# A change to a kernel

A Trainium2 kernel in raw Bass. Each change is traced through the code before it is run; then its result is given, and at the end why.

## The inputs

The reference program's inputs, by name, type and shape:

~~~text
L0_attn_x: float32 [16, 256, 256]
L0_attn_w_q: float32 [256, 256]
L0_attn_b_q: float32 [256]
L0_attn_w_k: float32 [256, 256]
L0_attn_b_k: float32 [256]
L0_attn_w_v: float32 [256, 256]
L0_attn_b_v: float32 [256]
L0_attn_w_g: float32 [256, 256]
L0_attn_b_g: float32 [256]
L0_attn_w_o: float32 [256, 256]
L0_attn_b_o: float32 [256]
L0_attn_gn_weight: float32 [256]
L0_attn_gn_bias: float32 [256]
L0_ffn_router_w: float32 [8, 256]
L0_ffn_gate_up_proj: float32 [8, 256, 1024]
L0_ffn_down_proj: float32 [8, 512, 256]
L0_ffn_shared_gate_w: float32 [256, 512]
L0_ffn_shared_up_w: float32 [256, 512]
L0_ffn_shared_down_w: float32 [512, 256]
~~~

## The kernel

This version passes the check below. Parts that the changes do not touch are left out, as marked.

~~~python
from contextlib import ExitStack
import numpy as np
import concourse.bass as bass
from concourse import mybir
F32 = mybir.dt.float32
F32R = mybir.dt.float32r
I32 = mybir.dt.int32
ALU = mybir.AluOpType
ACT = mybir.ActivationFunctionType
X = mybir.AxisListType.X
P = 128
SEQS, SEQ, D = 16, 256, 256
HEADS = 8
HD = D // HEADS
HALF = HD // 2
PAIRS = SEQS // 2
TOK = 2 * SEQ
TILES = TOK // P
NTILE = SEQS * SEQ // P
KT = D // P
EXPERTS, FF = 8, 512
FT = FF // P
# ... lines 23 to 25 left out
ROWS = 5
# ... lines 27 to 31 left out
N_IN = 8
ROUTE = 13
PASSES = ((0, 0), (0, 1), (1, 0))
def build(nc, x, w_q, b_q, w_k, b_k, w_v, b_v, w_g, b_g, w_o, b_o, gn_w, gn_b, router_w,
          gate_up, down, sh_gate, sh_up, sh_down, x_t, rotation, squares, token_seats, free_seats, out):
    ctx = ExitStack()
    with ctx:
        def scratch(name, shape, dt=F32):
            return nc.dram_tensor(name, shape, dt, kind="Internal").ap()
        def f32(ap):
            return ap.bitcast(F32)
        def tensors(stack):
            return lambda name, shape, dt=F32: stack.enter_context(nc.sbuf_tensor(name, shape, dt))
        xz_d = scratch("xz_d", [TOKENS + 1, 2 * D])
        seat_d = scratch("seat_d", [SEATS, SEAT], I32)
        sb = tensors(ctx)
        ident = sb("ident", [P, P])
        causal = sb("causal", [P, P])
        before = sb("before", [P, P])
# ... lines 51 to 66 left out
        wsd = sb("wsd", [P, FT, D])
        with ExitStack() as gates:
            gateT = tensors(gates)("gateT", [P, 2, KT, TOK])
# ... lines 70 to 85 left out
        rest = sb("rest", [P, 2 * TOK - 2 * EARLY * (EXPERTS - 1) - 5 * SLOTS - 8 * EXPERTS])
# ... lines 87 to 104 left out
        places = ExitStack()
        with places:
            p_sb = tensors(places)
            wsgu = p_sb("wsgu", [P, 2, 2, KT, FF], F32R)
            x_res = p_sb("x_res", [P, TILES, D])
            x1T = p_sb("x1T", [P, 2, KT, TOK], F32R)
            x1 = p_sb("x1", [P, TILES, D])
            wqk = p_sb("wqk", [P, 2, 2, KT, D], F32R)
            wvg = p_sb("wvg", [P, 2, KT, 2 * D], F32R)
            turned = p_sb("turned", [P, 2, 2, TOK])
# ... lines 115 to 131 stand in the diff
        w_gu_hi = sb("w_gu_hi", [P, EXPERTS, KT, 2 * FF], F32R)
        first = ExitStack()
# ... lines 134 to 140 stand in the diff
            raw_gu = e_sb("raw_gu", [P, 2, KT, FF])
        sb = tensors(ctx)
        xsT = sb("xsT", [P, 2, KT, P], F32R)
        e_act = sb("e_act", [P, FF])
        eh = sb("eh", [P, FF])
        ehT = sb("ehT", [P, FT, P])
        of = sb("of", [P, OUTS, D])
        with ExitStack() as early:
            e_sb = tensors(early)
# ... lines 150 to 157 stand in the diff
        mv2 = sb("mv2", [P, 2, 2])
        ln2_e = sb("ln2_e", [P, 2])
        ln2_r = sb("ln2_r", [P, 2])
        zs = sb("zs", [P, TILES, D])
        var = sb("var", [P, TILES * HEADS])
        var_e = sb("var_e", [P, TILES * HEADS])
        rstd = sb("rstd", [P, TILES * HEADS])
        stats = sb("stats", [P, TILES, 6])
# ... lines 166 to 170 left out
        duo = [ctx.enter_context(nc.psum_tensor(f"duo{i}", [P, 2, 512], F32)) for i in range(4)]
        def sim_duo(a, j):
            return (duo[0], duo[1], duo[3])[j % 3] if a == PAIRS - 1 else duo[j % 2]
        def sim_ring(a):
            return 3 if a == PAIRS - 1 else 2
        def q_k_bank(t, s):
            if t == 0:
                return duo[3 - s // 2][:, s % 2, :]
            if t == 2:
                return duo[2 + s // 2][:, s % 2, :]
            return duo[3][:, s % 2, :]
        def gate_bank(t, k):
            return duo[2][:, 1, :] if t == 1 else duo[1][:, k, :]
        def x1_duo(f):
            return duo[3] if f == PAIRS - 1 else duo[2]
        def xT_of(t):
            return x1T if t == 1 else xT
        def new(name):
            return ctx.enter_context(nc.semaphore(name))
        class sig:
# ... lines 191 to 194 left out
            r_in = new("r_in")
# ... lines 196 to 201 left out
            w_lo = new("w_lo")
# ... lines 203 to 232 left out
            o_ps = new("o_ps")
# ... lines 234 to 237 left out
            lnr_ok = new("lnr_ok")
            nm_ok = new("nm_ok")
            nmr_ok = new("nmr_ok")
            x1_ok = new("x1_ok")
            x1_out = new("x1_out")
            x1T_ps = new("x1T_ps")
            x1T_hi = new("x1T_hi")
            x1T_lo = new("x1T_lo")
# ... lines 246 to 251 stand in the diff
            lg_ok = new("lg_ok")
            dn_ps = new("dn_ps")
            zs_ok = new("zs_ok")
            zs_out = new("zs_out")
            zero_ok = new("zero_ok")
            zrow_out = new("zrow_out")
            free_out = new("free_out")
            route = new("route")
# ... lines 260 to 289 left out
            seat_in = [new(f"seat_in{i}") for i in range(TURNS)]
            xz_in = [new(f"xz_in{i}") for i in range(ROWS)]
            out_done = new("out_done")
        def at(value):
            return max(value, 0)
        def has(i):
            return 0 <= i < PAIRS
        def x1_of(p):
# ... lines 298 to 303 stand in the diff
            return dram.rearrange("(t q p) d -> t p q d", q=q, p=P)[t]
        def seat_wait(eng, s):
            eng.wait_ge(sig.seat_in[s % TURNS], 16 * (s // TURNS + 1))
        def rows_wait(eng, s):
            eng.wait_ge(sig.xz_in[s % ROWS], 16 * (s // ROWS + 1))
        def one(t):
            return slice(t, t + 1) if isinstance(t, int) else bass.ds(t, 1)
# ... lines 311 to 318 left out
        def _(sp):
# ... lines 320 to 339 left out
            sp.dma_start(wsd[:, :, :], sh_down.rearrange("(k p) n -> p k n", p=P)).then_inc(sig.r_in, 16)
            sp.dma_start(before[:, :], squares[:, 2 * P:3 * P]).then_inc(sig.r_in, 16)
            sp.dma_start(ones[:, :], squares[:, 3 * P:4 * P]).then_inc(sig.r_in, 16)
            sp.dma_start(priority[:, :], squares[:, 4 * P:4 * P + EXPERTS]).then_inc(sig.r_in, 16)
            sp.dma_start(slot_no[:, :], squares[:, 4 * P + EXPERTS:4 * P + EXPERTS + SLOTS]).then_inc(sig.r_in, 16)
            o = 4 * P + EXPERTS + SLOTS
            sp.dma_start(region[:, :], squares[:, o:o + EXPERTS]).then_inc(sig.r_in, 16)
            sp.dma_start(start[:, TILES, :], squares[:, o:o + EXPERTS]).then_inc(sig.r_in, 16)
            sp.dma_start(seats[:, :, :], token_seats.rearrange("p (t c) -> p t c", c=SEAT)).then_inc(sig.r_in, 16)
            sp.dma_start(seat_d, free_seats).then_inc(sig.free_out, 16)
            def gate_up_in(e):
# ... lines 351 to 357 stand in the diff
                    sp.dma_start(x_in[:, :, :], x_t[t + 1].rearrange("p (k n) -> p k n", k=KT)).then_inc(sig.xin, 16)
                if has(t - 2):
                    sp.wait_ge(sig.x1_ok, TILES * (t - 1))
                    if has(t - 1):
                        sp.dma_start(x_res[:, :, :], tile_rows(x, t - 1, TILES)).then_inc(sig.xres_in, 16)
                    sp.dma_start(tile_rows(xz_d[0:TOKENS, 0:D], t - 2, TILES), x1_of(t - 2)[:, :, :])\
                        .then_inc(sig.x1_out, 16)
                if t == PAIRS - 1:
                    sp.wait_ge(sig.g_ps, KT * PAIRS)
                    gate_up_in(0)
                    gate_up_in(1)
                    sp.wait_ge(sig.turned_ok, 2 * PAIRS)
                    gate_up_in(3)
# ... lines 371 to 376 stand in the diff
                    down_in(4)
                    sums_out(t - 3)
                    sp.wait_ge(sig.x1_out, 16 * PAIRS)
                    down_in(7)
                if has(t - 2) and t < PAIRS:
                    sums_out(t - 2)
            def sums_out(p):
# ... lines 384 to 398 left out
            sp.wait_ge(sig.gu_ps, 2 * FT * PAIRS)
# ... lines 400 to 410 left out
        def _(act):
# ... lines 412 to 419 left out
            def x_hi(t):
                for k in range(KT):
# ... lines 422 to 425 left out
                    nc.scalar.activation(xT_of(t)[:, 0, k, :], x_in[:, k, :], ACT.Copy).then_inc(sig.xT_hi, 1)
            x_hi(0)
            act.wait_ge(sig.wqk_in, 16 * 2)
            for g in range(2):
                cols = slice(P * g, P * (g + 1))
                nc.scalar.activation(wqk[:, :, 0, :, cols], raw_qk[:, :, :, cols], ACT.Copy).then_inc(sig.w_hi, 1)
            act.wait_ge(sig.wg_in, 16)
            nc.scalar.activation(wvg[:, 0, :, D:2 * D], raw_vg[:, :, D:2 * D], ACT.Copy).then_inc(sig.w_hi, 1)
            act.wait_ge(sig.center, 5)
            nc.scalar.activation(wvg[:, 0, :, 0:D], raw_vg[:, :, 0:D], ACT.Copy).then_inc(sig.w_hi, 1)
            def off_diagonal(a, j):
                act.wait_ge(sig.s_ps, 8 * a + j + 1)
                act.wait_ge(sig.av_ps, at(4 * a + j // 2 - 1))
                nc.scalar.activation(sims[:, j % 4, :, 1, :], sim_duo(a, j)[:, :, P:2 * P], ACT.Copy)\
                    .then_inc(sig.s_off, 1)
            def ret_copy(a, g):
                act.wait_ge(sig.av_ps, 4 * a + 2 * g + 2)
                act.wait_ge(sig.var_ok, 2 * a)
                nc.scalar.activation(retT[:, g, :], duo[2][:, g, :], ACT.Copy).then_inc(sig.retT_ok, 1)
            def squared(a):
                for i in range(2):
                    act.wait_ge(sig.rn_ps, a + 1)
                    nc.scalar.activation(retT[:, i, :], duo[3][:, i, :], ACT.Square, scale=float(HD) ** -0.5)\
                        .then_inc(sig.sq_ok, 1)
            def x1_hi(f):
                for k in range(KT):
                    act.wait_ge(sig.x1T_ps, f + 1)
                    act.wait_ge(sig.gu_ps, 2 * FT * f)
# ... lines 454 to 457 left out
                    nc.scalar.activation(x1T[:, 0, k, :], x1_duo(f)[:, k, :], ACT.Copy).then_inc(sig.x1T_hi, 1)
            def gate_act(t, parts=range(KT)):
                for k in parts:
                    act.wait_ge(sig.bias_in, 16 * 2)
                    act.wait_ge(sig.g_ps, KT * t + k + 1)
                    act.wait_ge(sig.yT_ok, at(KT * (t - 1)))
                    nc.scalar.activation(gateT[:, t % 2, k, :], gate_bank(t, k), ACT.Silu, bias=bias_g[:, k:k + 1])\
                        .then_inc(sig.gate_ok, 1)
            def logits_copy(f):
                act.wait_ge(sig.lgT_ps, f + 1)
                act.wait_ge(sig.lg_ps, f)
                nc.scalar.activation(lgT[:, :], x1_duo(f)[0:2 * EXPERTS, 0, :], ACT.Copy).then_inc(sig.lgT_ok, 1)
# ... lines 470 to 476 stand in the diff
                    act.wait_ge(sig.yT_ps, a + 1)
                    act.wait_ge(sig.o_ps, 2 * a)
                    nc.scalar.activation(yT[:, k, :], duo[3][:, k, :], ACT.Identity, bias=norm_b[:, k:k + 1],
                                         scale=norm_w[:, k:k + 1]).then_inc(sig.yT_n, 1)
            def y_top(a):
                for k in range(KT):
                    act.wait_ge(sig.yT_ok, KT * a + k + 1)
                    nc.scalar.activation(yT_hi[:, k, :], yT[:, k, :], ACT.Copy).then_inc(sig.yT_top, 1)
# ... lines 485 to 493 left out
            def expert_hi(e):
                act.wait_ge(sig.egu_in[e], 16)
                if e < 2:
                    act.wait_ge(sig.g_ps, KT * PAIRS)
                    act.wait_ge(sig.xT_lo, KT * PAIRS)
                elif e < 4:
                    act.wait_ge(sig.av_ps, 4 * PAIRS)
                elif e == 4:
# ... lines 502 to 507 stand in the diff
                nc.scalar.activation(wsgu[:, :, 0, :, :], raw_gu[:, :, :, :], ACT.Copy).then_inc(sig.w_hi, 1)
                nc.scalar.activation(wr[:, :, 0, :], raw_r[:, :, :], ACT.Copy).then_inc(sig.w_hi, 1)
                act.wait_ge(sig.c_in, 16 * 4)
                act.wait_ge(sig.w_lo, 4)
                nc.scalar.activation(wo_s[:, 0, :, :], wo[:, :, :], ACT.Copy).then_inc(sig.w_hi, 1)
            x_hi(1)
            gate_act(0)
            later_weights_hi()
            for t in range(1, PAIRS + 2):
# ... lines 517 to 530 left out
                if has(f):
                    x1_hi(f)
                    if t in (2, PAIRS):
                        squared(a)
                    if t == PAIRS:
                        expert_hi(0)
                if has(t):
                    gate_act(t, [0] if t == 1 else range(KT))
                if has(f):
                    logits_copy(f)
                    if t == PAIRS:
# ... lines 542 to 547 stand in the diff
                    for j in range(2):
                        off_diagonal(t, j)
                    gate_act(t, [1])
                    for j in range(2, 6):
                        off_diagonal(t, j)
                    ret_copy(t, 0)
                    x_hi(t + 1)
                    for j in range(6, 8):
                        off_diagonal(t, j)
# ... lines 557 to 580 stand in the diff
            def rows_hi(s):
                if is_slot(s):
                    act.wait_ge(sig.xsT_ps, at(s + 1))
                    act.wait_ge(sig.eg_ps, at(2 * s))
                    nc.scalar.activation(xsT[:, 0, :, :], duo[3][:, 0, 0:D].rearrange("p (k n) -> p k n", k=KT),
                                         ACT.Copy).then_inc(sig.xsT_hi, 1)
            rows_hi(0)
            for s in range(SLOTS):
# ... lines 589 to 591 left out
                nc.scalar.activation(e_act[:, :], duo[s % 2][:, 0, :], ACT.Silu, scale=f32(seat[:, s, :])[:, 2:3])\
# ... lines 593 to 597 left out
                nc.scalar.activation(ehT[:, :, :], duo[2][:, 0, :].rearrange("p (f n) -> p f n", f=FT), ACT.Copy)\
                    .then_inc(sig.ehT_ok, 1)
        @block.gpsimd
        def _(pool):
# ... lines 602 to 613 left out
            def second_x_lo():
                for k in range(KT):
                    pool.wait_ge(sig.xT_hi, KT + k + 1)
                    nc.gpsimd.tensor_tensor(xT_of(1)[:, 1, k, :], x_in[:, k, :], f32(xT_of(1)[:, 0, k, :]), ALU.subtract)\
# ... lines 618 to 632 left out
            def norm_scales(f):
                pool.wait_ge(sig.mv_ok, TILES * (f + 1))
                nc.gpsimd.tensor_scalar(ln_e[:, :], mv[:, :, 1], EPS, None, ALU.add).then_inc(sig.lne_ok, 1)
                nc.gpsimd.tensor_tensor(nm[:, :], mv[:, :, 0], minus_one[:, :], ALU.mult).then_inc(sig.nm_ok, 1)
# ... lines 637 to 642 left out
                nc.gpsimd.tensor_tensor(nmr[:, :], nm[:, :], ln_r[:, :], ALU.mult).then_inc(sig.nmr_ok, 1)
            def expert_rest(e, n):
                pool.wait_ge(sig.ew_hi, n)
                nc.gpsimd.tensor_tensor(w_gu[:, e, :, :].bitcast(F32R), w_gu[:, e, :, :], f32(w_gu_hi[:, e, :, :]),
                                        ALU.subtract).then_inc(sig.ew_lo2, 1)
            def seat_scores(p):
                pool.wait_ge(sig.scat, 16 * TILES * p)
                pool.wait_ge(sig.free_out, 16)
                pool.wait_ge(sig.r_in, 16 * N_IN)
# ... lines 652 to 671 left out
            for t in range(PAIRS + 2):
# ... lines 673 to 677 left out
                    if t == 0:
                        second_x_lo()
                    turn(t, 1)
                if has(a):
                    group_rstd(a)
                    residual(a)
                if t == PAIRS:
                    norm_scales(a)
# ... lines 686 to 692 stand in the diff
            def gather(s):
                if s >= ROWS:
                    pool.wait_ge(sig.sum_ok, s - ROWS + 1)
                if s == ROWS - 1:
                    pool.wait_ge(sig.lg_ps, PAIRS)
                if s == EARLY:
                    pool.wait_ge(sig.zs_out, 16 * PAIRS)
                seat_wait(pool, s)
                known = xz_d[0:TOKENS - TOK, :] if s < EARLY else xz_d
# ... lines 702 to 737 left out
        def _(dve):
            def x_lo(t):
                for k in range(KT):
                    dve.wait_ge(sig.xT_hi, KT * t + k + 1)
                    nc.vector.tensor_tensor(xT_of(t)[:, 1, k, :], x_in[:, k, :], f32(xT_of(t)[:, 0, k, :]), ALU.subtract)\
                        .then_inc(sig.xT_lo, 1)
            def products(t, s):
# ... lines 745 to 748 left out
                for f, to in enumerate((turned, cross)):
                    last = nc.vector.scalar_tensor_tensor(
                        out=to[:, g, side, :].rearrange("p (b n) -> p b n", b=2),
                        in0=q_k_bank(t, s).rearrange("p (b n) -> p b n", b=2),
                        scalar=bias_qk[:, side, g:g + 1],
                        in1=over(rot[:, 4 * side + 2 * g + f, :], 2), op0=ALU.add, op1=ALU.mult)
                last.then_inc(sig.prod_ok, 1)
            def swap(t, g):
                dve.wait_ge(sig.prod_ok, 4 * t + 2 * g + 2)
                dve.wait_ge(sig.turned_ok, at(2 * (t - 1) + g + 1))
                nc.vector.stream_shuffle(swapped[:, g, :, :], cross[:, g, :, :],
                                         [(i + HALF) % HD for i in range(HD)]).then_inc(sig.swap_ok, 1)
            def masked(a, quad):
                for j in range(2 * quad, 2 * quad + 2):
                    dve.wait_ge(sig.s_off, 8 * a + j + 1)
                    dve.wait_ge(sig.av_ps, at(4 * a + j // 2 - 1))
                    src = sim_duo(a, j)[:, :, :].rearrange("p h (b q) -> p h b q", q=P)[:, :, 0:3:2, :]
                    mask = bass.AP(causal[:, :].tensor, 0, [[P, P], [0, 2], [0, 2], [1, P]])
                    nc.vector.tensor_tensor(sims[:, j % 4, :, 0::2, :], src, mask, ALU.mult).then_inc(sig.s_diag, 1)
            def v_biased(t):
                for i in range(2):
                    dve.wait_ge(sig.v_ps, 2 * t + i + 1)
                    dve.wait_ge(sig.av_ps, 4 * t)
                    nc.vector.tensor_tensor(v[:, 2 * i:2 * i + 2, :], duo[0][:, i, :].rearrange("p (q n) -> p q n", q=2),
                                            over(bias_v[:, :], 2), ALU.add).then_inc(sig.v_ok, 1)
            def x1_lo(f):
                for k in range(KT):
                    dve.wait_ge(sig.x1T_hi, KT * f + k + 1)
                    nc.vector.tensor_tensor(x1T[:, 1, k, :], x1_duo(f)[:, k, :], f32(x1T[:, 0, k, :]), ALU.subtract)\
# ... lines 778 to 785 left out
            def group_norm(a):
                if a == 0:
                    dve.wait_ge(sig.zrow_out, 16)
                for i in range(2):
                    dve.wait_ge(sig.rstd_ok, 2 * a + i + 1)
                    dve.wait_ge(sig.yT_ps, a)
                    nc.vector.tensor_tensor(
                        y[:, 2 * i:2 * i + 2, :].rearrange("p q (h d) -> p (q h) d", d=HD),
                        duo[3][:, i, :].rearrange("p (h d) -> p h d", d=HD),
                        each(rstd[:, 16 * i:16 * i + 16], HD), ALU.mult)\
                        .then_inc(sig.rn_ok, 1)
            def gated(a):
                for k in range(KT):
                    dve.wait_ge(sig.yT_n, KT * a + k + 1)
                    dve.wait_ge(sig.gate_ok, KT * a + k + 1)
                    nc.vector.tensor_tensor(yT[:, k, :], yT[:, k, :], gateT[:, a % 2, k, :], ALU.mult)\
                        .then_inc(sig.yT_ok, 1)
            def y_rest(a):
                for k in range(KT):
                    dve.wait_ge(sig.yT_top, KT * (a - 1) + k + 1)
                    nc.vector.tensor_tensor(yT_lo[:, k, :], yT[:, k, :], f32(yT_hi[:, k, :]), ALU.subtract)\
                        .then_inc(sig.yT_rest, 1)
            def shared_product(f, j):
# ... lines 809 to 816 stand in the diff
                dve.wait_ge(sig.zs_out, 16 * p)
                nc.vector.tensor_tensor(
                    zs[:, 2 * i:2 * i + 2, :], duo[2][:, i, :].rearrange("p (q n) -> p q n", q=2),
                    x1_of(p)[:, 2 * i:2 * i + 2, :], ALU.add)\
                    .then_inc(sig.zs_ok, 1)
            def output_sum(a, halves=range(2)):
                for i in halves:
                    dve.wait_ge(sig.o_ps, 2 * a + i + 1)
                    dve.wait_ge(sig.xb_ok, a + 1)
                    nc.vector.tensor_tensor(
                        x_res[:, 2 * i:2 * i + 2, :], duo[3][:, i, :].rearrange("p (q n) -> p q n", q=2),
# ... lines 828 to 838 left out
            def expert_lo(e, n):
                dve.wait_ge(sig.ew_hi, n)
                nc.vector.tensor_tensor(w_gu[:, e, :, :].bitcast(F32R), w_gu[:, e, :, :], f32(w_gu_hi[:, e, :, :]),
                                        ALU.subtract).then_inc(sig.ew_lo, 1)
            def shared_weights_lo():
                dve.wait_ge(sig.w_hi, 5)
                nc.vector.tensor_tensor(wsgu[:, :, 1, :, :], raw_gu[:, :, :, :], f32(wsgu[:, :, 0, :, :]), ALU.subtract)\
                    .then_inc(sig.w_lo, 1)
            def later_weights_lo():
                dve.wait_ge(sig.w_hi, 7)
                nc.vector.tensor_tensor(wr[:, :, 1, :], raw_r[:, :, :], f32(wr[:, :, 0, :]), ALU.subtract)\
                    .then_inc(sig.w_lo, 1)
                nc.vector.tensor_tensor(wo_s[:, 1, :, :], wo[:, :, :], f32(wo_s[:, 0, :, :]), ALU.subtract)\
                    .then_inc(sig.w_lo, 1)
# ... lines 853 to 862 stand in the diff
                nc.vector.tensor_scalar(count_up[:, :], count[:, :], float(add), None, ALU.add).then_inc(sig.plan, 1)
                dve.wait_ge(sig.plan, first_ + 2)
                nc.vector.tensor_scalar(slots_i[:, :], count_up[:, :], 7, None, ALU.logical_shift_right)\
                    .then_inc(sig.plan, 1)
                dve.wait_ge(sig.plan, first_ + 3)
                nc.vector.tensor_copy(slots_f[:, :], slots_i[:, :]).then_inc(sig.plan, 1)
                dve.wait_ge(sig.plan, first_ + 4)
            def plan_early():
# ... lines 871 to 875 left out
                nc.vector.tensor_scalar(skip[:, :], slots_f[:, :], -float(P), float(TOKENS), ALU.mult, ALU.add)\
# ... lines 877 to 881 left out
                nc.vector.tensor_tensor(skipped[:, :, :], passed[:, :, :], over(skip[:, 0:EXPERTS - 1], EARLY), ALU.mult)\
# ... lines 883 to 887 left out
                nc.vector.scalar_tensor_tensor(out=slot_row[:, 0:EARLY], in0=slot_no[:, 0:EARLY], scalar=float(P),
                                               in1=slot_r[:, 0:EARLY], op0=ALU.mult, op1=ALU.add).then_inc(sig.plan, 1)
# ... lines 890 to 892 left out
            def plan_counts():
# ... lines 894 to 898 left out
                nc.vector.tensor_tensor(early_n[:, 1:EXPERTS], early_end[:, 1:EXPERTS], early_end[:, 0:EXPERTS - 1],
                                        ALU.subtract).then_inc(sig.plan, 1)
                dve.wait_ge(sig.plan, 19)
                nc.vector.tensor_tensor(count[:, :], slots_f[:, :], early_n[:, :], ALU.subtract).then_inc(sig.plan, 1)
                nc.vector.tensor_tensor(skip[:, 0:EXPERTS - 1], early_n[:, 1:EXPERTS], slots_f[:, 0:EXPERTS - 1],
                                        ALU.subtract).then_inc(sig.plan, 1)
# ... lines 905 to 907 left out
            def plan_late():
# ... lines 909 to 912 left out
                nc.vector.tensor_scalar(skip[:, 0:EXPERTS - 1], skip[:, 0:EXPERTS - 1], float(P), float(TOKENS),
                                        ALU.mult, ALU.add).then_inc(sig.plan, 1)
                dve.wait_ge(sig.plan, 24)
                nc.vector.tensor_tensor(skipped[:, 0:late, :], passed[:, 0:late, :], over(skip[:, 0:EXPERTS - 1], late),
                                        ALU.mult).then_inc(sig.plan, 1)
                nc.vector.tensor_reduce(slot_e[:, EARLY:SLOTS], passed[:, 0:late, :], X, ALU.add).then_inc(sig.plan, 1)
                nc.vector.tensor_scalar(slot_row[:, EARLY:SLOTS], slot_no[:, 0:late], early_n[:, 0:1], float(P),
                                        ALU.add, ALU.mult).then_inc(sig.plan, 1)
# ... lines 921 to 928 left out
            def choose(p):
                dve.wait_ge(sig.lg_ps, p + 1)
                dve.wait_ge(sig.r_in, 16 * N_IN)
                parts = x1_duo(p)[:, 1, 0:2 * TILES * EXPERTS].rearrange("p (q h e) -> p q h e", h=2, e=EXPERTS)
                nc.vector.tensor_reduce(logits[:, :, :], parts.rearrange("p q h e -> p q e h"), X, ALU.add)\
                    .then_inc(sig.route, 1)
                dve.wait_ge(sig.route, at(ROUTE * p + 1))
                dve.wait_ge(sig.pow_ok, at(p))
                nc.vector.tensor_reduce(top[:, :], logits[:, :, :], X, ALU.max).then_inc(sig.route, 1)
                dve.wait_ge(sig.route, at(ROUTE * p + 2))
                nc.vector.tensor_tensor(hot[:, :, :], logits[:, :, :], each(top[:, :], EXPERTS), ALU.is_equal)\
                    .then_inc(sig.route, 1)
                dve.wait_ge(sig.route, at(ROUTE * p + 3))
                nc.vector.tensor_tensor(ranked[:, :, :], hot[:, :, :], over(priority[:, :], TILES), ALU.mult)\
                    .then_inc(sig.route, 1)
                dve.wait_ge(sig.route, at(ROUTE * p + 4))
                nc.vector.tensor_reduce(first_of[:, :], ranked[:, :, :], X, ALU.max).then_inc(sig.route, 1)
                dve.wait_ge(sig.route, at(ROUTE * p + 5))
# ... lines 947 to 949 left out
            def find_seats(p):
                dve.wait_ge(sig.rank_ps, at(p + 1))
                totals = x1_duo(p)[:, 1, 3 * TILES * EXPERTS:4 * TILES * EXPERTS].rearrange("p (q e) -> p q e", e=EXPERTS)
                ranks = x1_duo(p)[:, 1, 2 * TILES * EXPERTS:3 * TILES * EXPERTS].rearrange("p (q e) -> p q e", e=EXPERTS)
                for q in range(TILES):
                    dve.wait_ge(sig.route, at(ROUTE * p + 6 + q))
                    nc.vector.tensor_tensor(start[:, q + 1, :], start[:, q, :], totals[:, q, :], ALU.add)\
                        .then_inc(sig.route, 1)
                dve.wait_ge(sig.route, at(ROUTE * p + 10))
                nc.vector.tensor_tensor(spot[:, :, :], ranks, start[:, 0:TILES, :], ALU.add).then_inc(sig.route, 1)
                dve.wait_ge(sig.route, at(ROUTE * p + 11))
                dve.wait_ge(sig.hot_ok, at(p + 1))
                nc.vector.tensor_tensor(spot[:, :, :], spot[:, :, :], hot[:, :, :], ALU.mult).then_inc(sig.route, 1)
                dve.wait_ge(sig.route, at(ROUTE * p + 12))
                nc.vector.tensor_reduce(place[:, :], spot[:, :, :], X, ALU.add).then_inc(sig.route, 1)
                dve.wait_ge(sig.route, at(ROUTE * p + 13))
                dve.wait_ge(sig.scat, at(16 * TILES * p))
# ... lines 967 to 969 left out
            for g in range(2):
                cols = slice(P * g, P * (g + 1))
                dve.wait_ge(sig.w_hi, g + 1)
                nc.vector.tensor_tensor(wqk[:, :, 1, :, cols], raw_qk[:, :, :, cols], f32(wqk[:, :, 0, :, cols]),
                                        ALU.subtract).then_inc(sig.w_lo, 1)
            def rest_of_vg(n, cols):
                dve.wait_ge(sig.w_hi, n)
                nc.vector.tensor_tensor(wvg[:, 1, :, cols], raw_vg[:, :, cols], f32(wvg[:, 0, :, cols]), ALU.subtract)\
                    .then_inc(sig.w_lo, 1)
# ... lines 979 to 989 left out
            for k in range(KT):
                nc.vector.scalar_tensor_tensor(out=v_heads[:, k], in0=each(mean_v[:, k, :], HD), scalar=-1.0 / HD,
                                               in1=v_heads[:, k], op0=ALU.mult, op1=ALU.add).then_inc(sig.center, 1)
            nc.vector.scalar_tensor_tensor(out=b_heads, in0=each(mean_b[:, :], HD), scalar=-1.0 / HD,
                                           in1=b_heads, op0=ALU.mult, op1=ALU.add).then_inc(sig.center, 1)
# ... lines 995 to 1002 left out
            for t in range(1, PAIRS + 2):
# ... lines 1004 to 1007 left out
                elif has(a):
# ... lines 1009 to 1028 left out
                        v_biased(t)
                if t == 1:
                    variance(a)
                    masked(t, 0)
                    masked(t, 1)
                    masked(t, 2)
                    group_norm(a)
                    masked(t, 3)
# ... lines 1037 to 1046 stand in the diff
                    last_products(f)
                elif has(f):
# ... lines 1049 to 1074 stand in the diff
                    gated(a)
                if t == 1:
                    v_biased(t + 1)
# ... lines 1078 to 1083 stand in the diff
                        x1_lo(a)
                    if t <= PAIRS:
                        shared_sum(f, 1)
                    if t == PAIRS:
                        plan_early()
                if t == 1:
                    output_sum(a, [0])
# ... lines 1091 to 1094 left out
                elif has(a) and t < PAIRS:
                    output_sum(a)
            def rows_lo(s):
                if is_slot(s):
                    dve.wait_ge(sig.xsT_hi, at(s + 1))
                    nc.vector.tensor_tensor(xsT[:, 1, :, :], duo[3][:, 0, 0:D].rearrange("p (k n) -> p k n", k=KT),
                                            f32(xsT[:, 0, :, :]), ALU.subtract).then_inc(sig.xsT_lo, 1)
            def slot_act(s):
# ... lines 1103 to 1106 left out
                nc.vector.scalar_tensor_tensor(out=eh[:, :], in0=duo[s % 2][:, 1, :], scalar=f32(seat[:, s, :])[:, 2:3],
                                               in1=e_act[:, :], op0=ALU.mult, op1=ALU.mult).then_inc(sig.eh_ok, 1)
            def slot_sum(s):
# ... lines 1110 to 1113 left out
                nc.vector.tensor_tensor(of[:, s % OUTS, :], duo[2][:, 1, 0:D], xz[:, s % ROWS, D:2 * D], ALU.add)\
# ... lines 1115 to 1119 left out
            def slot_norm(s):
                dve.wait_ge(sig.mv2_ok, s + 1)
                dve.wait_ge(sig.lnr2_ok, s + 1)
                nc.vector.tensor_scalar(of[:, s % OUTS, :], of[:, s % OUTS, :], mv2[:, s % 2, 0:1],
                                        ln2_r[:, s % 2:s % 2 + 1], ALU.subtract, ALU.mult).then_inc(sig.of_ok, 1)
# ... lines 1125 to 1143 left out
        def _(pe):
            mm = nc.tensor.matmul
            def three(out_, left, right, kt, start=True, stop=True):
                for k in range(kt):
                    for n, (a, b) in enumerate(PASSES):
                        last = mm(out_, left(a, k), right(b, k), start=start and k == 0 and n == 0,
                                  stop=stop and k == kt - 1 and n == len(PASSES) - 1)
                return last
            def project(t, s):
                side, g = s % 2, s // 2
                if t == 0:
                    pe.wait_ge(sig.xT_hi, KT)
                    pe.wait_ge(sig.w_hi, g + 1)
                    for n, (a, b) in enumerate(PASSES):
                        if n == 1:
                            pe.wait_ge(sig.xT_lo, KT)
                        if n == 2:
                            pe.wait_ge(sig.w_lo, g + 1)
                        for k in range(KT):
                            last = mm(q_k_bank(t, s), wqk[:, side, a, k, P * g:P * (g + 1)], xT_of(t)[:, b, k, :],
                                      start=n + k == 0, stop=n == len(PASSES) - 1 and k == KT - 1)
                    last.then_inc(sig.qk_ps, 1)
# ... lines 1166 to 1171 left out
                elif s < 2:
                    pe.wait_ge(sig.prod_ok, 4 * (t - 1) + 2)
                    pe.wait_ge(sig.z_ok, at(2 * (t - 2) + s + 1))
# ... lines 1175 to 1178 left out
            def similarities(a, quad):
                b, g = quad % 2, quad // 2
                pe.wait_ge(sig.turned_ok, 2 * a + g + 1)
                if quad == 0:
# ... lines 1183 to 1185 left out
                    pe.wait_ge(sig.h_ok, at(FT * (a - 1)))
                if quad == 1 and a == PAIRS - 1:
                    pe.wait_ge(sig.z_ok, 2 * a)
                for kb in range(2):
                    key = SEQ * b + P * kb
                    for i in range(4):
# ... lines 1192 to 1195 left out
                        last = mm(sim_duo(a, j)[:, i % 2, SEQ * kb:SEQ * kb + SEQ - P * kb],
                                  turned[rows, g, 1, key:key + P], turned[rows, g, 0, key:SEQ * (b + 1)],
                                  start=True, stop=True)
                        if kb and i % 2:
                            last.then_inc(sig.s_ps, 1)
            def values(a, n):
                b, g = n % 2, n // 2
                pe.wait_ge(sig.s_diag, 8 * a + 2 * n + 2)
                if b == 0:
                    pe.wait_ge(sig.zs_ok, at(2 * (a - 2) + g + 1))
# ... lines 1206 to 1210 left out
                for kb in range(2):
                    for i in range(4):
# ... lines 1213 to 1215 left out
                        last = mm(duo[2][HD * i:HD * (i + 1), g, lo:SEQ * (b + 1)],
# ... lines 1217 to 1219 left out
                last.then_inc(sig.av_ps, 1)
            def v_project(t):
                if t == 0:
                    pe.wait_ge(sig.w_lo, 4)
# ... lines 1224 to 1226 left out
                for q in range(TILES):
                    last = three(duo[0][:, q // 2, D * (q % 2):D * (q % 2 + 1)],
                                 lambda part, k: xT_of(t)[:, part, k, q * P:(q + 1) * P],
                                 lambda part, k: wvg[:, part, k, 0:D], KT)
                    if q % 2:
                        last.then_inc(sig.v_ps, 1)
            def gate_project(t, parts=range(KT)):
                if t == 0:
                    pe.wait_ge(sig.w_lo, 3)
                for n in parts:
# ... lines 1237 to 1241 left out
            def ret_transposes(a):
# ... lines 1243 to 1247 left out
                for g in range(2):
                    for q in range(TILES):
                        last = nc.tensor.transpose(duo[3][:, q // 2, D * (q % 2) + P * g:D * (q % 2) + P * (g + 1)],
                                                   retT[:, g, q * P:(q + 1) * P], ident[:, :])
                last.then_inc(sig.rn_ps, 1)
            def x1_transposes(f):
# ... lines 1254 to 1260 left out
                for k in range(KT):
                    for q in range(TILES):
                        last = nc.tensor.transpose(x1_duo(f)[:, k, q * P:(q + 1) * P],
                                                   x1_of(f)[:, q, k * P:(k + 1) * P], ident[:, :])
                last.then_inc(sig.x1T_ps, 1)
            def router(f):
                pe.wait_ge(sig.x1T_lo, KT * (f + 1))
                if f == 0:
                    pe.wait_ge(sig.w_lo, 6)
                    pe.wait_ge(sig.r_in, 16 * N_IN)
                for k in range(KT):
                    for part in range(2):
                        last = mm(x1_duo(f)[0:2 * EXPERTS, 0, :], wr[:, k, :, :].rearrange("p h e -> p (h e)"),
                                  x1T[:, part, k, :], start=k + part == 0, stop=k + part == KT)
                last.then_inc(sig.lgT_ps, 1)
            def gate_up_shared(f, j, i):
                if i == 0:
                    if j < 2:
# ... lines 1279 to 1283 left out
                        elif has(f + 1):
                            pe.wait_ge(sig.s_diag, 8 * (f + 2))
                        else:
                            pe.wait_ge(sig.h_ok, FT * f)
                    else:
                        pe.wait_ge(sig.h_ok, FT * f + j - 1)
                three(duo[j % 2][:, i, :], lambda part, k: wsgu[:, i, part, k, j * P:(j + 1) * P],
                      lambda part, k: x1T[:, part, k, :], KT).then_inc(sig.gu_ps, 1)
            def logits_transposes(f):
                pe.wait_ge(sig.lgT_ok, f + 1)
                for q in range(TILES):
                    last = nc.tensor.transpose(x1_duo(f)[:, 1, 2 * q * EXPERTS:2 * (q + 1) * EXPERTS],
                                               lgT[:, q * P:(q + 1) * P], ident[0:2 * EXPERTS, 0:2 * EXPERTS])
                last.then_inc(sig.lg_ps, 1)
            def rank(f):
# ... lines 1299 to 1301 left out
                mm(x1_duo(f)[:, 1, 2 * w:3 * w], before[:, :], flat, start=True, stop=True)
                mm(x1_duo(f)[:, 1, 3 * w:4 * w], ones[:, :], flat, start=True, stop=True).then_inc(sig.rank_ps, 1)
            def y_transposes(a):
                pe.wait_ge(sig.rn_ok, 2 * (a + 1))
                for k in range(KT):
                    for q in range(TILES):
                        last = nc.tensor.transpose(duo[3][:, k, q * P:(q + 1) * P], y[:, q, k * P:(k + 1) * P], ident[:, :])
                last.then_inc(sig.yT_ps, 1)
            def slot_transposes(s):
                if is_slot(s):
                    if s == 0:
                        pe.wait_ge(sig.lgT_ok, PAIRS)
                    rows_wait(pe, s)
                    pe.wait_ge(sig.xsT_lo, at(s))
                    for k in range(KT):
                        last = nc.tensor.transpose(duo[3][:, 0, k * P:(k + 1) * P], xz[:, s % ROWS, k * P:(k + 1) * P], ident[:, :])
# ... lines 1318 to 1323 stand in the diff
                    return last
                if half == 0:
                    if f == PAIRS - 1:
# ... lines 1327 to 1336 stand in the diff
                    down_part(2, [FT - 1])
                    if f == PAIRS - 1:
                        slot_transposes(0)
                    down_part(3, range(FT)).then_inc(sig.dn_ps, 1)
            def output(a):
                pe.wait_ge(sig.c_in, 16 * 4)
                pe.wait_ge(sig.yT_ok, KT * (a + 1))
                if in_parts(a):
                    pe.wait_ge(sig.yT_rest, KT * a)
                    if a == 1:
                        pe.wait_ge(sig.w_lo, 7)
                for q in range(TILES):
                    if in_parts(a):
                        halves = (yT_hi, yT_lo)
                        last = three(duo[3][:, q // 2, D * (q % 2):D * (q % 2 + 1)],
                                     lambda part, k: halves[part][:, k, q * P:(q + 1) * P],
                                     lambda part, k: wo_s[:, part, k, :], KT)
                    else:
                        for k in range(KT):
                            last = mm(duo[3][:, q // 2, D * (q % 2):D * (q % 2 + 1)], yT[:, k, q * P:(q + 1) * P],
                                      wo[:, k, :], start=(k == 0), stop=(k == KT - 1))
                    if q % 2:
                        last.then_inc(sig.o_ps, 1)
# ... lines 1360 to 1433 left out
            def slot_gate_up(s, e):
# ... lines 1435 to 1437 left out
                for half in range(2):
                    three(duo[s % 2][:, half, :], lambda part, k: xsT[:, part, k, :],
                          lambda part, k: gu_flat[part][:, bass.ds(e * (KT * 2 * FF) + (k * 2 + half) * FF, FF)],
                          KT).then_inc(sig.eg_ps, 1)
            def slot_down(s, e):
# ... lines 1443 to 1447 left out
                for f in range(FT):
                    last = mm(duo[2][:, 1, 0:D], ehT[:, f, :], dn_flat[:, bass.ds(e * (FT * D) + f * D, D)],
                              start=(f == 0), stop=(f == FT - 1))
                last.then_inc(sig.ed_ps, 1)
            def slot_hidden(s):
# ... lines 1453 to 1455 left out
                for f in range(FT):
                    last = nc.tensor.transpose(duo[2][:, 0, f * P:(f + 1) * P], eh[:, f * P:(f + 1) * P], ident[:, :])
                last.then_inc(sig.ehT_ps, 1)
# ... lines 1459 to 1474 left out
def tables():
# ... lines 1476 to 1484 left out
    for group in range(2):
        heads = decay[4 * group:4 * group + 4, None]
        for e in range(2):
            for i, table in enumerate((np.cos(angle), np.sin(angle) * (1 - 2 * e))):
# ... lines 1489 to 1509 left out
def kernel(**inputs):
# ... lines 1511 to 1528 left out
    x_t = np.asarray(inputs["L0_attn_x"]).reshape(PAIRS, TOK, KT, P).transpose(0, 3, 2, 1)
    give("x_t", np.ascontiguousarray(x_t).reshape(PAIRS, P, KT * TOK))
# ... lines 1531 to 1536 left out
~~~

## The check

Each version is built for the chip and then run in the instruction-level simulator with its race detector on. The run must end, and the outputs must be finite and agree with the reference within bounds. A version can fail by a data race, a semaphore race, a deadlock, NaN or inf, wrong values, a read of memory that it has not written, or a refusal by the build. The simulator fills memory that was never written with NaN and refuses most reads of bytes that still belong to an earlier tile.

## Change 1, to the kernel above

~~~diff
--- before.py
+++ after.py
@@ -115,17 +115,21 @@
             cross = p_sb("cross", [P, 2, 2, TOK])
             swapped = p_sb("swapped", [P, 2, 2, TOK])
             rot = p_sb("rot", [P, 8, SEQ])
-            early_gu = p_sb("early_gu", [P, 2, KT * 2 * FF])
+            early_gu = p_sb("early_gu", [P, KT * 2 * FF])
+            wo_s = p_sb("wo_s", [P, 2, KT, D], F32R)
+            yT_hi = p_sb("yT_hi", [P, KT, TOK], F32R)
             xT = p_sb("xT", [P, 2, KT, TOK], F32R)
             x_in = p_sb("x_in", [P, KT, TOK])
-            spare = p_sb("spare", [P, 2 * TOK])
+            hT_lo1 = p_sb("hT_lo1", [P, 2, TOK], F32R)
             v = p_sb("v", [P, TILES, D])
             sims = p_sb("sims", [P, 4, 2, 3, P])
             retT = p_sb("retT", [P, 2, TOK])
-            yT_lo = p_sb("yT_lo", [P, KT, TOK], F32R)
+            hT_lo2 = p_sb("hT_lo2", [P, 2, TOK], F32R)
             y = p_sb("y", [P, TILES, D])
             yT = p_sb("yT", [P, KT, TOK])
-            early_hi = p_sb("early_hi", [P, 2, KT * 2 * FF])
+            early_hi = p_sb("early_hi", [P, KT * 2 * FF])
+            yT_lo = p_sb("yT_lo", [P, KT, TOK], F32R)
+            spare = p_sb("spare", [P, 2 * TOK])
         sb = tensors(ctx)
         w_dn = sb("w_dn", [P, EXPERTS, FT, D])
         w_gu = sb("w_gu", [P, EXPERTS, KT, 2 * FF])
@@ -134,7 +138,9 @@
         with first:
             f_sb = tensors(first)
             s_act = f_sb("s_act", [P, 2, TOK])
-            hT = f_sb("hT", [P, FT, TOK])
+            with ExitStack() as plain:
+                hT = tensors(plain)("hT", [P, FT, TOK])
+            hT_hi = f_sb("hT_hi", [P, FT, TOK], F32R)
         with ExitStack() as early:
             e_sb = tensors(early)
             e_rest = e_sb("e_rest", [P, 2 * TOK])
@@ -150,8 +156,7 @@
             with ExitStack() as raw:
                 raw_qk = tensors(raw)("raw_qk", [P, 2, KT, D])
                 raw_vg = tensors(raw)("raw_vg", [P, KT, 2 * D])
-            wo_s = e_sb("wo_s", [P, 2, KT, D], F32R)
-            yT_hi = e_sb("yT_hi", [P, KT, TOK], F32R)
+            wsd_s = e_sb("wsd_s", [P, 2, FT, D], F32R)
             lgT = e_sb("lgT", [2 * EXPERTS, TOK])
         xz = sb("xz", [P, ROWS, 2 * D])
         st2 = sb("st2", [P, 2, 6])
@@ -246,6 +251,10 @@
             gu_ps = new("gu_ps")
             sact_ok = new("sact_ok")
             h_ok = new("h_ok")
+            h_top = new("h_top")
+            h_rest = new("h_rest")
+            wsd_hi = new("wsd_hi")
+            wsd_lo = new("wsd_lo")
             lgT_ps = new("lgT_ps")
             lgT_ok = new("lgT_ok")
             lg_ps = new("lg_ps")
@@ -298,6 +307,10 @@
             return x1_last if p == PAIRS - 1 else x1
         def in_parts(a):
             return 1 <= a < PAIRS - 1
+        def h_parts(f):
+            return 0 <= f < PAIRS - 2
+        def hT_lo(j):
+            return (hT_lo1, hT_lo2)[j // 2][:, j % 2, :]
         def is_slot(s):
             return 0 <= s < SLOTS
         def tile_rows(dram, t, q):
@@ -351,7 +364,6 @@
                 sp.dma_start(w_gu[:, e, :, :], gate_up[e].rearrange("(k p) n -> p k n", p=P))\
                     .then_inc(sig.egu_in[e], 16)
             gate_up_in(EXPERTS - 2)
-            gate_up_in(EXPERTS - 1)
             def step(t):
                 if t and has(t + 1):
                     sp.wait_ge(sig.xT_lo, KT * (t + 1))
@@ -371,6 +383,8 @@
                     gate_up_in(4)
                     gate_up_in(5)
                 if t == PAIRS:
+                    sp.wait_ge(sig.o_ps, 2 * (PAIRS - 1))
+                    gate_up_in(7)
                     sp.wait_ge(sig.s_ps, 8 * PAIRS)
                     gate_up_in(2)
                 if t == PAIRS + 1:
@@ -470,7 +484,13 @@
             def shared_act(f, j):
                 act.wait_ge(sig.gu_ps, 2 * FT * f + 2 * j + 1)
                 act.wait_ge(sig.h_ok, at(FT * f + j - 1))
+                act.wait_ge(sig.h_rest, at(min(FT * f + j - 1, FT * (PAIRS - 2))))
                 nc.scalar.activation(s_act[:, j % 2, :], duo[j % 2][:, 0, :], ACT.Silu).then_inc(sig.sact_ok, 1)
+            def h_high(f, j):
+                if h_parts(f):
+                    act.wait_ge(sig.h_ok, FT * f + j + 1)
+                    act.wait_ge(sig.dn_ps, 2 * f)
+                    nc.scalar.activation(hT_hi[:, j, :], s_act[:, j % 2, :], ACT.Copy).then_inc(sig.h_top, 1)
             def y_scaled(a):
                 for k in range(KT):
                     act.wait_ge(sig.c_in, 16 * 4)
@@ -502,6 +522,8 @@
                     act.wait_ge(sig.var_ok, 2 * PAIRS)
                 elif e == 5:
                     act.wait_ge(sig.o_ps, 2 * PAIRS)
+                elif e == 7:
+                    act.wait_ge(sig.o_ps, 2 * (PAIRS - 1))
                 nc.scalar.activation(w_gu_hi[:, e, :, :], w_gu[:, e, :, :], ACT.Copy).then_inc(sig.ew_hi, 1)
             def later_weights_hi():
                 act.wait_ge(sig.raw_in, 16 * 3)
@@ -542,6 +564,7 @@
                         expert_hi(1)
                     if t == PAIRS + 1:
                         expert_hi(5)
+                        expert_hi(7)
                 if has(t + 1) and t != 1:
                     x_hi(t + 1)
                 if t == 1:
@@ -557,24 +580,30 @@
                     ret_copy(t, 1)
                 if has(f):
                     shared_act(f, 0)
+                    h_high(f, 0)
                     shared_act(f, 1)
+                    h_high(f, 1)
                     if t == PAIRS:
                         y_scaled(a)
                         expert_hi(2)
                     shared_act(f, 2)
+                    h_high(f, 2)
                     if t == PAIRS:
                         expert_hi(3)
-                    if t == 3:
-                        expert_hi(EXPERTS - 2)
-                    if t == 4:
-                        expert_hi(EXPERTS - 1)
                     shared_act(f, 3)
+                    h_high(f, 3)
                     if t == PAIRS:
                         expert_hi(4)
                 if has(a) and t < PAIRS:
                     y_scaled(a)
+                if t == 1:
+                    act.wait_ge(sig.r_in, 16 * N_IN)
+                    act.wait_ge(sig.w_lo, 4)
+                    nc.scalar.activation(wsd_s[:, 0, :, :], wsd[:, :, :], ACT.Copy).then_inc(sig.wsd_hi, 1)
                     if in_parts(a):
                         y_top(a)
+                    if t == 3:
+                        expert_hi(EXPERTS - 2)
             act.wait_ge(sig.gu_ps, 2 * FT * PAIRS)
             for e in range(4):
                 act.dma_start(w_dn[:, e, :, :], down[e].rearrange("(k p) n -> p k n", p=P)).then_inc(sig.edn_in, 16)
@@ -686,7 +715,7 @@
                 if has(f) and t <= PAIRS:
                     take_seats(f)
             pool.wait_ge(sig.plan_ok, 2)
-            expert_rest(5, EXPERTS)
+            expert_rest(5, EXPERTS - 1)
             pool.wait_ge(sig.zrow_out, 16)
             pool.wait_ge(sig.x1_out, 16 * PAIRS)
             pool.wait_ge(sig.zs_out, 16 * (PAIRS - 1))
@@ -809,8 +838,14 @@
                 dve.wait_ge(sig.gu_ps, 2 * FT * f + 2 * j + 2)
                 dve.wait_ge(sig.sact_ok, FT * f + j + 1)
                 dve.wait_ge(sig.dn_ps, 2 * f)
-                nc.vector.tensor_tensor(hT[:, j, :], duo[j % 2][:, 1, :], s_act[:, j % 2, :], ALU.mult)\
+                to = s_act[:, j % 2, :] if h_parts(f) else hT[:, j, :]
+                nc.vector.tensor_tensor(to, duo[j % 2][:, 1, :], s_act[:, j % 2, :], ALU.mult)\
                     .then_inc(sig.h_ok, 1)
+            def h_low(f, j):
+                if h_parts(f):
+                    dve.wait_ge(sig.h_top, FT * f + j + 1)
+                    nc.vector.tensor_tensor(hT_lo(j), s_act[:, j % 2, :], f32(hT_hi[:, j, :]), ALU.subtract)\
+                        .then_inc(sig.h_rest, 1)
             def shared_sum(p, i):
                 dve.wait_ge(sig.dn_ps, 2 * p + i + 1)
                 dve.wait_ge(sig.x1_ok, TILES * (p + 1))
@@ -853,10 +888,11 @@
             def last_products(f):
                 shared_product(f, 0)
                 shared_product(f, 1)
-                expert_lo(3, 6)
+                expert_lo(3, 5)
                 for j in range(2, FT):
                     shared_product(f, j)
-                expert_lo(4, 7)
+                expert_lo(4, 6)
+                expert_lo(7, 8)
             def counted(first_, add):
                 nc.vector.tensor_tensor(count[:, :], start[:, TILES, :], region[:, :], ALU.subtract).then_inc(sig.plan, 1)
                 dve.wait_ge(sig.plan, first_ + 1)
@@ -1037,10 +1073,14 @@
                 elif t == PAIRS:
                     x1_lo(f)
                     variance(a)
-                    expert_lo(0, 3)
+                    expert_lo(0, 2)
                 elif has(a):
                     x1_lo(f)
                     variance(a)
+                if t == 2:
+                    dve.wait_ge(sig.wsd_hi, 1)
+                    nc.vector.tensor_tensor(wsd_s[:, 1, :, :], wsd[:, :, :], f32(wsd_s[:, 0, :, :]), ALU.subtract)\
+                        .then_inc(sig.wsd_lo, 1)
                 if has(t + 1):
                     x_lo(t + 1)
                 if t == PAIRS + 1:
@@ -1049,26 +1089,26 @@
                     shared_product(f, 0)
                     if t < PAIRS:
                         choose(f)
+                        h_low(f, 0)
                         shared_product(f, 1)
                     group_norm(a)
+                    h_low(f, 1)
                     if t == PAIRS:
                         shared_product(f, 1)
                         choose(f)
                         gated(a)
                     shared_product(f, 2)
                     find_seats(f)
+                    h_low(f, 2)
                     if t == PAIRS:
                         output_sum(a)
                         statistics(a)
                         moments(a)
-                    if t == 3:
-                        expert_lo(EXPERTS - 2, 1)
-                    if t == 4:
-                        expert_lo(EXPERTS - 1, 2)
                     shared_product(f, 3)
+                    h_low(f, 3)
                     if t == PAIRS:
-                        expert_lo(1, 4)
-                        expert_lo(2, 5)
+                        expert_lo(1, 3)
+                        expert_lo(2, 4)
                 if t == 1:
                     shared_weights_lo()
                 if has(a) and t < PAIRS:
@@ -1078,6 +1118,8 @@
                     later_weights_lo()
                 if in_parts(a):
                     y_rest(a)
+                    if t == 3:
+                        expert_lo(EXPERTS - 2, 1)
                 if has(f):
                     shared_sum(f, 0)
                     if t == PAIRS:
@@ -1318,6 +1360,13 @@
                     last.then_inc(sig.xsT_ps, 1)
             def shared_down(f, half):
                 def down_part(q, parts):
+                    if h_parts(f):
+                        for n in parts:
+                            for m, (a, b) in enumerate(PASSES):
+                                left = hT_lo(n) if a else hT_hi[:, n, :]
+                                last = mm(duo[2][:, q // 2, D * (q % 2):D * (q % 2 + 1)], left[:, q * P:(q + 1) * P],
+                                          wsd_s[:, b, n, :], start=n + m == 0, stop=n == FT - 1 and m == len(PASSES) - 1)
+                        return last
                     for n in parts:
                         last = mm(duo[2][:, q // 2, D * (q % 2):D * (q % 2 + 1)], hT[:, n, q * P:(q + 1) * P],
                                   wsd[:, n, :], start=(n == 0), stop=(n == FT - 1))
@@ -1327,10 +1376,12 @@
                         pe.wait_ge(sig.zs_ok, 2 * f)
                     else:
                         pe.wait_ge(sig.route, ROUTE * f + 11)
-                    pe.wait_ge(sig.h_ok, FT * (f + 1) - 1)
+                    if f == 0:
+                        pe.wait_ge(sig.wsd_lo, 1)
+                    pe.wait_ge(sig.h_rest if h_parts(f) else sig.h_ok, FT * (f + 1) - 1)
                     down_part(0, range(FT - 1))
                     down_part(2, range(FT - 1))
-                    pe.wait_ge(sig.h_ok, FT * (f + 1))
+                    pe.wait_ge(sig.h_rest if h_parts(f) else sig.h_ok, FT * (f + 1))
                     down_part(0, [FT - 1])
                     down_part(1, range(FT)).then_inc(sig.dn_ps, 1)
                 else:
~~~

### Trace

1. The diff, in order.
- Places pool: `early_gu` and `early_hi` are halved. `wo_s`, `yT_hi`, `hT_lo1` and `hT_lo2` enter; `yT_lo` and `spare` move to the end.
- `first`: `hT` is opened in an inner stack and `hT_hi` follows it. `early`: `wsd_s` replaces `wo_s` and `yT_hi` there.
- Four new semaphores: `h_top`, `h_rest`, `wsd_hi`, `wsd_lo`. Two helpers: `h_parts`, `hT_lo`.
- SP: the load of expert 7 moves from the start to t == PAIRS, behind `o_ps`.
- ACT: `shared_act` gains an `h_rest` wait; `h_high` is added; `expert_hi(7)` moves to t == PAIRS + 1; a `wsd_s` high copy appears under `if t == 1:`; `expert_hi(EXPERTS - 2)` moves below it.
- Pool: `expert_rest` count becomes 7.
- DVE: `shared_product` writes `s_act` in place for early f; `h_low` is added; the `wsd_s` remainder comes at t == 2; `expert_lo` counts are renumbered; `expert_lo(EXPERTS - 2, 1)` moves behind `y_rest`.
- PE: `shared_down` gets a three-pass branch and waits on `h_rest`.

2. Space, per partition. In the places pool `early_gu` goes from 2*2048*4 = 16 KiB to 8 KiB, and `early_hi` the same: 16 KiB freed. `wo_s` (2*2*256*4 = 4 KiB), `yT_hi` (4), `hT_lo1` (4) and `hT_lo2` (4) add 16 KiB. `yT_lo` and `spare` only move. Net zero. In `early`, `wo_s` 4 + `yT_hi` 4 leave and `wsd_s` (2*4*256*4 = 8 KiB) enters, net zero. `hT` and `hT_hi` are both 8 KiB, the second over the first. No growth.

3. Do the overlays still match the expert slots? Adding the places offsets in KiB: `wsgu` 0-16, `x_res` 16-20, `x1T` 20-28, `x1` 28-32, all under `w_dn` (32 KiB). Then `wqk` 32-40, `wvg` 40-48, `turned` 48-56, `cross` 56-64, `swapped` 64-72, `rot` 72-80, `early_gu` 80-88, and `wo_s` plus `yT_hi` 88-96. These are `w_gu` experts 0 to 7. So `early_gu` protects expert 6, and expert 7 lies on `wo_s` and `yT_hi`; its load waits for `o_ps` at 2*(PAIRS-1) = 14, when output(6) and with it the last part-wise output is finished. Then `w_gu_hi`: `xT` 96-104, `x_in` and `hT_lo1` 104-112, `v` and `sims` 112-128, `retT` and `hT_lo2` 128-136, `y` and `yT` 136-144, `early_hi` 144-152, `yT_lo` and `spare` 152-160. Expert 6 again meets `early_hi`. The layout is consistent.

4. Is the first write of `wsd_s` safe over the raw weights? It takes the 8 KiB of `raw_qk` (2*2*256*4). The ACT copy waits `act.wait_ge(sig.w_lo, 4)`, and the first four `w_lo` increments are the two `wqk` remainders and the two `rest_of_vg` ones, the last readers printed. It also waits `r_in` at 16*N_IN, which covers the `wsd` load. The DVE remainder waits `wsd_hi` 1, and PE waits `wsd_lo` 1 at f == 0. Writer before reader on each link.

5. Can the new hidden chain for f = 0 block? The order on ACT is `shared_act(0,0)`, `h_high(0,0)`, `shared_act(0,1)`, and so on. DVE does `shared_product(0,0)` (`h_ok` 1), then `h_low(0,0)` waits `h_top` 1, which `h_high(0,0)` gives after `h_ok` 1 and `dn_ps` 0. `shared_act(0,2)` reuses `s_act` slot 0 and waits `h_rest` at min(0+2-1, 24) = 1, so the remainder was taken before the overwrite. For j = 3 the value is 2. At f = 6 the min caps at 4*6 = 24, the total that f = 0..5 delivers. PE reads `hT_hi` and both halves of `hT_lo` after `h_rest` 3 and 4. This chain closes.

6. Which block holds `y_top` now? After the change ACT reads:
`if has(a) and t < PAIRS:` / `y_scaled(a)`
`if t == 1:` / two waits / the `wsd_s` copy / `if in_parts(a):` / `y_top(a)` / `if t == 3:` / `expert_hi(EXPERTS - 2)`.
The context lines of `y_top` keep their deeper indentation, which formerly put them under `has(a) and t < PAIRS`. With the new `if t == 1:` inserted above, they belong to that block, as does the `t == 3` test.

7. What does `a` equal at t = 1? The line that sets it is left out, but DVE at t == 1 calls `group_norm(a)` before `v_biased(t + 1)` and `masked(t, ...)`, and ACT at t == PAIRS runs `y_scaled(a)` beside the last pair, which fits a = t - 1. So a = 0, and `in_parts(0)` is `1 <= 0`, false. Independently of that, the block is entered only on one trip, so `y_top` can run for at most one a. The test `t == 3` inside `t == 1` is never true.

8. Who else raises `yT_top`? The printed increment is in `y_top` alone: `.then_inc(sig.yT_top, 1)`, KT = 2 per call. The waiter is `y_rest`: `dve.wait_ge(sig.yT_top, KT * (a - 1) + k + 1)`. DVE calls it under `if in_parts(a):`, at the loop's own level, for every a from 1 to 6. At t = 2, a = 1, k = 0 it waits for 1, while the value is 0. Even one `y_top` would leave a = 2 waiting for 3.

9. Following the stop: DVE never passes that wait, so `yT_rest` stays 0. PE in `output(1)` waits `sig.yT_rest` at KT*1 = 2 and stops. Then `o_ps` does not reach 4, later sums do not form, and SP, ACT and Pool run into waits on those engines. Before the stop at t = 2 the work resembles the earlier schedule, with the additions of steps 4 and 5, so nothing found fails sooner.

10. The second consequence: `expert_hi(6)` is never issued, so `ew_hi` gets seven of the eight increments, and `expert_lo(7, 8)` could not be met either. `expert_lo(6, 1)` at t = 3 would wait too. Both lie behind the earlier stop.

11. Operands: `h_high` on ACT and `h_low` on DVE work SBUF to SBUF, and the matmul operands are both F32R in SBUF, with outputs of 256 columns in `duo[2]`, half a bank each. No new access by GpSimd to PSUM. Nothing seen for the build to refuse.

12. Weighing: the layout, the new semaphores and the split of the hidden activations hold. The high half of `yT` is never produced while DVE waits for it on every schedule, from t = 2. The forecast is a run that stops with DVE on `yT_top` and PE on `yT_rest`.

Verdict before the run: it deadlocks (chance of passing: 2 in 100).

### Result

The version deadlocked.

~~~text
DeadlockException: Deadlock detected!
simulate(): machine quiescent with 9 timeline(s) still parked — deadlock:
  Core 0: DVE is stuck at I-3234 (TensorTensor, kernel.py:835): yT_top (Sem139) is 0 and must be >= 1. Nothing found on this core adds to it.
  Core 0: PE is stuck at I-5641 (EventSemaphore, just before kernel.py:1191): yT_rest (Sem140) is 0 and must be >= 2. DVE I-3234 (TensorTensor, kernel.py:835) would add 1, but DVE is stuck at it; 11 more instructions would add to it.
  Core 0: ACT is stuck at I-940 (EventSemaphore, just before kernel.py:453): s_ps (Sem125) is 16 and must be >= 17. PE I-5675 (Matmult, kernel.py:1238) would add 1, but comes 32 instructions after I-5641, where PE is stuck; 47 more instructions would add to it.
  Core 0: SP is stuck at I-90 (DMACopy, kernel.py:399): zs_ok (Sem167) is 0 and must be >= 2. DVE I-3240 (TensorTensor, kernel.py:853) would add 1, but comes 3 instructions after I-3234, where DVE is stuck; 15 more instructions would add to it.
  Core 0: PL is stuck at I-2025 (TensorScalarPtr, kernel.py:664): mv_ok (Sem145) is 4 and must be >= 8. DVE I-3277 (BNStatsAggregate, kernel.py:873) would add 1, but comes 26 instructions after I-3234, where DVE is stuck; 27 more instructions would add to it.
~~~

## Trying a fix

Steps 6 to 8 found this fault. The message agrees: DVE waits for `yT_top` 1 at 0, nothing left adds to it, and PE parks on `yT_rest` 2. Moving `y_top` and `expert_hi(EXPERTS - 2)` back under `if has(a) and t < PAIRS:` also restores `ew_hi` 1.

~~~diff
--- before.py
+++ after.py
@@ -597,12 +597,12 @@
                 if has(a) and t < PAIRS:
                     y_scaled(a)
+                    if in_parts(a):
+                        y_top(a)
+                    if t == 3:
+                        expert_hi(EXPERTS - 2)
                 if t == 1:
                     act.wait_ge(sig.r_in, 16 * N_IN)
                     act.wait_ge(sig.w_lo, 4)
                     nc.scalar.activation(wsd_s[:, 0, :, :], wsd[:, :, :], ACT.Copy).then_inc(sig.wsd_hi, 1)
-                    if in_parts(a):
-                        y_top(a)
-                    if t == 3:
-                        expert_hi(EXPERTS - 2)
             act.wait_ge(sig.gu_ps, 2 * FT * PAIRS)
             for e in range(4):
~~~

ACT then gives `yT_top` twice for each a from 1 to 6, as `y_rest` counts. `expert_hi` runs in the order 6, 0, 1, 2, 3, 4, 5, 7, which matches the renumbered `ew_hi` waits up to 8. No space changes. The risk is a second fault after t = 2 in the new overlays, above all a left-out use of `spare` or of the moved tiles; the printed waits appear to cover them. Chance of passing: 85 in 100.

The patched version passed the check.

The pass confirms that `y_rest` and `expert_lo(EXPERTS - 2, 1)` get their increments, and that no second fault of the new overlays shows in the check; the patched version was not run on a chip. The patch cures the fault with no wait added or loosened, and gives up no part of the change. Only `y_top` moves back to its former block: before change 1, `expert_hi(EXPERTS - 2)` stood under `if has(f):`, between `shared_act(f, 2)` and `shared_act(f, 3)`. The copy into `wsd_s` could also stand inside `has(a) and t < PAIRS`, after the two restored tests. The forecast's doubt about `spare` was a guess at left-out lines.

## Why change 1 failed

A wait for at least a count passes only when the semaphore reaches that count, so enough increments must be issued that do not themselves depend on the wait. The rule comes from the code and from the message. Before the change the indentation of `y_top` put it under `if has(a) and t < PAIRS:`, so each a for which `in_parts(a)` holds had its increments. A chip would hang too (not run): the Trainium skill's page on debugging hangs names unsatisfiable semaphore waits as a cause of hangs.

The trace in hindsight. The forecast was right, by the real cause. Steps 6 to 8 decided it, and step 9's chain to PE agrees with the message. Two details are false, and neither touches the forecast. Step 4 gives `raw_qk` 8 KiB, but 2*2*256*4 bytes is 4 KiB: `wsd_s` covers `raw_qk` and `raw_vg` together, and the wait for `w_lo` 4 serves both. Step 7 puts `group_norm(a)` before `masked(t, ...)`, but at t == 1 it follows `masked(t, 0)` to `masked(t, 2)` and precedes only `masked(t, 3)`. Step 7 inferred `a = t - 1`, because the line that sets a is left out; the message bears out that no `y_top` was emitted. Step 3's overlay map rests on printed allocations, step 4 partly on left-out lines; the patched version keeps both as they are and passes. The missing `expert_hi(6)` of step 10 is mended there as well, since `if t == 3:` stands outside `if t == 1:`.

To carry over. When a new `if` is inserted above unchanged context lines in a Python-built kernel, read which block those lines now belong to, then recount the increments of every semaphore they raise against its waits on every engine.
